# A change to a kernel

A Trainium2 kernel in raw Bass. Each change is traced through the code before it is run; then its result is given, and at the end why.

## The inputs

The reference program's inputs, by name, type and shape:

~~~text
x: float32 [2048, 512]
adj: float32 [2048, 2048]
L1_gnn_W: float32 [8, 512, 64]
L1_gnn_a1: float32 [8, 64]
L1_gnn_a2: float32 [8, 64]
L1_gnn_W1: float32 [256, 512]
L1_gnn_b1: float32 [256]
L1_gnn_W2: float32 [128, 256]
L1_gnn_b2: float32 [128]
L1_gnn_W3: float32 [256, 128]
L1_gnn_b3: float32 [256]
L1_gnn_W4: float32 [512, 256]
L1_gnn_b4: float32 [512]
~~~

## The kernel

This version passes the check below. Parts that the changes do not touch are left out, as marked.

~~~python
from contextlib import ExitStack, nullcontext
import concourse.bass as bass
from concourse import mybir
F32 = mybir.dt.float32
F32R = mybir.dt.float32r
U8 = mybir.dt.uint8
ALU = mybir.AluOpType
ACT = mybir.ActivationFunctionType
AX_X = mybir.AxisListType.X
P = 128
N = 2048
F = 512
T = N // P
H = 8
# ... lines 15 to 17 left out
G8 = 8
# ... lines 19 to 30 left out
def refine_rsqrt(v, chain, count, d, root, y, tmp):
    v.reciprocal(y, root).then_inc(chain, 1)
    v.wait_ge(chain, count + 1)
    v.tensor_tensor(tmp, y, y, ALU.mult).then_inc(chain, 1)
    v.wait_ge(chain, count + 2)
    v.tensor_tensor(tmp, tmp, d, ALU.mult).then_inc(chain, 1)
    v.wait_ge(chain, count + 3)
    v.tensor_scalar(tmp, tmp, -0.5, 1.5, ALU.mult, ALU.add).then_inc(chain, 1)
    v.wait_ge(chain, count + 4)
    v.tensor_tensor(y, y, tmp, ALU.mult).then_inc(chain, 1)
# ... lines 41 to 49 left out
def load_half_rows(sp, rows, rows_loaded, adj_t, half, i, slot):
    sp.dma_start(rows[:, slot, :], adj_t[bass.ds(i * P, P), half * GW:(half + 1) * GW]
# ... lines 52 to 59 left out
def smooth_features(nc, ctx, sems, places, ring, bank, ident, G, rows, rows_loaded, x, adj, adj_t):
# ... lines 61 to 73 left out
    mv = sb("l0_mv", [P, T, 2])
    var = sb("l0_var", [P, T])
    root = sb("l0_root", [P, T])
    rstd = sb("l0_rstd", [P, T])
    nmr = sb("l0_nmr", [P, T])
    tmp = sb("l0_tmp", [P, T])
# ... lines 80 to 94 left out
    ln_chain = sem("l0_ln_chain")
# ... lines 96 to 164 left out
    def vector(v, ahead):
# ... lines 166 to 168 left out
        def statistics(c):
            lo, hi = CHUNKS[c]
            v.wait_ge(x_loaded[c], 16)
            for t in range(lo, hi):
                v.bn_stats(stats[:, t - lo, :], h[:, t, :]).then_inc(ln_chain, 1)
                link("stats", t)
        def variances(c):
            lo, hi = CHUNKS[c]
            for k in range(hi - lo):
                v.wait_ge(ln_chain, links["stats", lo + k])
                v.bn_aggr(mv[:, lo + k, :], stats[:, k, :]).then_inc(ln_chain, 1)
                link("mv", lo + k)
            v.wait_ge(ln_chain, links["mv", hi - 1])
            v.tensor_scalar(var[:, lo:hi], mv[:, lo:hi, 1], EPS, None, ALU.add).then_inc(var_ready, 1)
        def refine(c, n):
            part_of = slice(*CHUNKS[c])
            d, at, yy, to = var[:, part_of], root[:, part_of], rstd[:, part_of], tmp[:, part_of]
            if n == 0:
                v.wait_ge(ln_root, c + 1)
                v.reciprocal(yy, at).then_inc(ln_chain, 1)
                link("refined", c, 0)
                return
            v.wait_ge(ln_chain, links["refined", c, n - 1])
            if n == 1:
                v.tensor_tensor(to, yy, yy, ALU.mult).then_inc(ln_chain, 1)
            elif n == 2:
                v.tensor_tensor(to, to, d, ALU.mult).then_inc(ln_chain, 1)
            elif n == 3:
                v.tensor_scalar(to, to, -0.5, 1.5, ALU.mult, ALU.add).then_inc(ln_chain, 1)
            elif n == 4:
                v.tensor_tensor(yy, yy, to, ALU.mult).then_inc(ln_chain, 1)
            else:
                v.scalar_tensor_tensor(out=nmr[:, part_of], in0=mv[:, part_of, 0], scalar=-1.0,
# ... lines 202 to 204 left out
        def cut_lo(s):
            v.wait_ge(hi_ready, s + 1)
            v.tensor_tensor(s_lo[:, s % 2, :], step_source(s), s_hi[:, s % 2, :].bitcast(F32),
                            ALU.subtract).then_inc(lo_ready, 1)
        def cut_x_lo(s):
            i, count, hi, lo = x_of(s)
            v.wait_ge(x_hi_ready, count + 1)
            v.scalar_tensor_tensor(out=lo, in0=h[:, i, :], scalar=dinv[:, i, :], in1=hi.bitcast(F32),
                                   op0=ALU.mult, op1=ALU.subtract).then_inc(x_ready, 1)
        def add_now(i):
# ... lines 215 to 220 left out
            v.scalar_tensor_tensor(out=now[:, slot, :], in0=rows[:, slot, :], scalar=1.0,
                                   in1=now[:, slot, :], op0=ALU.mult, op1=ALU.add,
                                   accum_out=part[:, i, 0:1]).then_inc(summed, 1)
        def add_kept(i):
            if i == 0:
                v.wait_ge(sums_loaded[0], 32)
            v.scalar_tensor_tensor(out=kept_half(i), in0=rows_k[:, i % SLOTS, :], scalar=1.0,
                                   in1=kept_half(i), op0=ALU.mult, op1=ALU.add,
                                   accum_out=part[:, i, 1:2]).then_inc(summed, 1)
        def degree(i):
            v.wait_ge(summed, 2 * i + 2)
            v.tensor_scalar(deg[:, i, :], part[:, i, 0:1], part[:, i, 1:2], 2.0, ALU.add,
                            ALU.add).then_inc(deg_ready, 1)
# ... lines 234 to 237 left out
        def invert(i):
            v.wait_ge(root_ready, i + 1)
            v.reciprocal(y[:, i, :], droot[:, i, :]).then_inc(inv_chain, 1)
# ... lines 241 to 244 left out
        def correct(i):
            v.wait_ge(inv_chain, INV * i + 2)
            v.tensor_scalar(ytmp[:, i, :], ytmp[:, i, :], -0.25, 1.5, ALU.mult,
                            ALU.add).then_inc(inv_chain, 1)
# ... lines 249 to 365 left out
        for k in range(G8):
# ... lines 367 to 369 left out
            v.scalar_tensor_tensor(out=G[:, n, :], in0=bank[k][:], scalar=hdinv[:, n, :],
                                   in1=G[:, n, :], op0=ALU.mult, op1=ALU.add).then_inc(g_done, 1)
        v.wait_ge(part_kept, G8)
        for s in range(FIRST_LATE + 1, STEPS):
# ... lines 374 to 376 left out
            if k < G8:
# ... lines 378 to 382 left out
                v.scalar_tensor_tensor(out=G[:, k, :], in0=G[:, k, :], scalar=hdinv[:, k, :],
                                       in1=base[:, k % 2, :], op0=ALU.mult, op1=ALU.add
# ... lines 385 to 387 left out
        for k in range(G8):
            wait_for_sum(v, STEPS - 1, k)
            v.scalar_tensor_tensor(out=G[:, k, :], in0=bank[k][:], scalar=hdinv[:, k, :],
                                   in1=G[:, k, :], op0=ALU.mult, op1=ALU.add).then_inc(g_done, 1)
    def scalar(a):
        def take_ln_root(c):
            part_of = slice(*CHUNKS[c])
            a.wait_ge(var_ready, c + 1)
            a.activation(root[:, part_of], var[:, part_of], ACT.Sqrt).then_inc(ln_root, 1)
        def normalise(c, lo, hi):
            a.wait_ge(norm_ready, c + 1)
            for t in range(lo, hi):
                a.activation(h[:, t, :], h[:, t, :], ACT.Relu, bias=nmr[:, t:t + 1],
                             scale=rstd[:, t:t + 1]).then_inc(h_ready, 1)
# ... lines 402 to 417 left out
        normalise(0, 0, 1)
        a.wait_ge(summed, 1)
        cut_hi(0)
        normalise(0, 1, 2)
        take_root(0)
        normalise(0, 2, 3)
        cut_x_hi(0)
        normalise(0, 3, 4)
# ... lines 426 to 437 left out
        normalise(1, 4, 6)
        cut_hi(7)
        take_root(6)
        normalise(1, 6, 8)
# ... lines 442 to 450 left out
        normalise(2, 8, 10)
# ... lines 452 to 454 left out
        normalise(2, 10, 12)
        for i in range(9, T):
# ... lines 457 to 459 left out
            if i < 13:
                normalise(3, i + 3, i + 4)
# ... lines 462 to 464 left out
    def gpsimd(p):
        p.memset(ident[:], 0.0).then_inc(ident_made, 1)
        p.wait_ge(ident_made, 1)
        p.affine_select(out=ident[:], in_=ident[:], compare_op=ALU.not_equal, fill=1.0, base=0,
# ... lines 469 to 517 left out
def in_turns(count, *stages):
    for k in range(count + max(lag for _, lag in stages)):
        yield k
        for work, lag in stages:
            if 0 <= k - lag < count:
                work(k - lag, (k - lag) % 2)
def spread_and_project(nc, sems, first, ring, bank, G, rows, rows_loaded, mask, wh, e, fac, args, ident, x, adj_t, w,
# ... lines 525 to 528 left out
    with ExitStack() as ctx:
# ... lines 530 to 539 left out
        mv = sb("l1_mv", [P, T, 2], side="right")
        var = sb("l1_var", [P, T], side="right")
        root = sb("l1_root", [P, T], side="right")
        tmp = sb("l1_tmp", [P, T], side="right")
        rstd = sb("l1_rstd", [P, T], side="right")
        nmr = sb("l1_nmr", [P, T], side="right")
# ... lines 546 to 558 left out
        ln_chain = sem("l1_ln_chain")
# ... lines 560 to 562 left out
        dst_top = sb("l2_dst_top", [P, 1, H], side="right")
        tile_top = sb("l2_tile_top", [P, H], side="right")
        top = sb("l2_top", [H, 1], side="right")
        ones = sb("l2_ones", [H, P], side="right")
        top_on_diagonal = sb("l2_top_on_diagonal", [H, H], side="right")
# ... lines 568 to 584 left out
        top_ready = sem("l2_top_ready")
# ... lines 586 to 591 left out
        args_ready = sem("l2_args_ready")
# ... lines 593 to 597 left out
        s_n, d_m = e[:, :, 0:H], e[:, :, H:2 * H]
# ... lines 599 to 602 left out
        def sync(sp, spread_scores, keep_wh, e_late):
# ... lines 604 to 610 left out
            for n, a in enumerate((a1, a2)):
                row = a.rearrange("h d -> (h d)").rearrange("(o f) -> o f", o=1)
                sp.dma_start(a_b[:, n, :], row.to_broadcast([P, F])).then_inc(w_loaded, 16)
            def load_turn(g, j, shift):
                for r in range(SLOTS):
                    sp.wait_ge(lo_ready, T * g + SLOTS * j + r + 1 - SLOTS)
                    sp.wait_ge(mask_done, T * g + SLOTS * j + r + 1 - SLOTS)
                    load_half_rows(sp, rows, rows_loaded, adj_t, g, SLOTS * j + r + shift, r)
            for g in range(2):
                for j in range(1 - g, HALF_TURNS):
                    load_turn(g, j, G8)
                with sp.Fori(HALF_TURNS, T // SLOTS) as j:
                    load_turn(g, j, -G8)
            sp.wait_ge(x1_done, T)
            sp.dma_start(x1_store.rearrange("(t p) f -> p t f", p=P), x1[:]).then_inc(x1_stored, 16)
            def store_e(q):
                sp.wait_ge(e_copied, q + 1)
                sp.dma_start(e_rows[:, q * 512:(q + 1) * 512], turned_e(q, e_late)).then_inc(stored if q >= 2 else first_stored, 16)
            store_e(0)
            sp.wait_ge(first_stored, 16)
            spread_scores(0)
            keep_wh(0)
            keep_wh(1)
            keep_wh(2)
            store_e(1)
            sp.wait_ge(first_stored, 32)
            spread_scores(1)
            keep_wh(3)
            store_e(2)
            store_e(3)
            sp.wait_ge(stored, 32)
            sp.wait_ge(x1_stored, 16)
        def scalar(a, between):
            first_scalar(a)
            def cut_first():
                for r in range(SLOTS):
                    a.wait_ge(rows_loaded[r], 16 * (T // SLOTS) + 16)
                    if r < 2:
                        a.wait_ge(first_slot_free, 2 * T + r + 1)
                    a.wait_ge(slot_free, r + 1)
                    a.activation(a_hi[:, r % 2, :], rows[:, r, :], ACT.Copy).then_inc(hi_ready, 1)
            def cut_hi(g, turns):
                with a.Fori(*turns) as j:
                    for r in range(SLOTS):
                        a.wait_ge(rows_loaded[r], 16 * (T // SLOTS * (1 + g) + j) + 16)
                        a.wait_ge(slot_free, T * g + SLOTS * j + r + 1 - g)
                        if g and r == 1:
                            a.wait_ge(acc_done, G8)
                        a.activation(a_hi[:, r % 2, :], rows[:, r, :], ACT.Copy).then_inc(hi_ready, 1)
            def roots(g):
                half = slice(G8 * g, G8 * (g + 1))
                a.wait_ge(var_ready, g + 1)
                a.activation(root[:, half], var[:, half], ACT.Sqrt).then_inc(ln_root, 1)
            cut_first()
            cut_hi(0, (1, T // SLOTS))
            a.wait_ge(slot_free, T + 1)
            cut_hi(1, (0, 3))
            roots(0)
            cut_hi(1, (3, T // SLOTS))
            def cut_turned(t, b):
                a.wait_ge(turned, t + 3)
                a.wait_ge(wh_summed, t + 1)
                if t == 1:
                    a.wait_ge(acc_done, 2 * G8)
                a.activation(g_hi[:, b, :], bank[b][:], ACT.Copy).then_inc(t_hi_ready, 1)
            def normalise(t, b):
                a.wait_ge(turned, t + 1)
                a.activation(h2[:, b, :], x1[:, t, :], ACT.Relu, bias=nmr[:, t:t + 1],
                             scale=rstd[:, t:t + 1]).then_inc(h_ready, 1)
            def take_wh(t, b):
                a.wait_ge(wh_summed, t + 3)
                a.activation(wh[:, t, :, 0:HD], per_head(bank[2 + b][:]), ACT.Copy).then_inc(wh_ready, 1)
            a.sem_inc(wh_ready, 2)
            a.wait_ge(norm_ready, 1)
            a.wait_ge(mask_done, 2 * T)
# ... lines 686 to 692 stand in the diff
                    a.activation(tmp[:, 0:G8], root[:, 0:G8], ACT.Exp, scale=0.0).then_inc(table_loaded, 1)
                if k == G8:
                    a.wait_ge(norm_ready, 2)
                    a.wait_ge(x1_done, T)
                between(k)
        def factors(a, n):
            tiles = GROUPS[n]
            a.wait_ge(args_ready, n + 1)
            a.activation(fac["A"][:, tiles, :], args[0][:, tiles, :], ACT.Exp).then_inc(fac_ready, 1)
            a.activation(fac["C"][:, tiles, :], args[0][:, tiles, :], ACT.Exp, scale=SLOPE).then_inc(fac_ready, 1)
        def last_wh(a):
            a.wait_ge(wh_summed, T + 2)
            a.activation(wh[:, T - 1, :, 0:HD], per_head(bank[2 + (T - 1) % 2][:]), ACT.Copy).then_inc(wh_ready, 1)
        def late_factors(a):
            a.wait_ge(args_ready, 5)
            a.activation(args[2][:], args[1][:], ACT.Relu, scale=SLOPE - 1.0).then_inc(args_ready, 1)
            a.wait_ge(args_ready, 6)
            a.activation(args[1][:], args[1][:], ACT.Relu, scale=1.0 - SLOPE).then_inc(args_ready, 1)
            a.activation(fac["B"][:], args[2][:], ACT.Exp, scale=-1.0).then_inc(fac_ready, 1)
            a.wait_ge(args_ready, 7)
            a.activation(fac["D"][:], args[1][:], ACT.Exp, scale=-1.0).then_inc(fac_ready, 1)
        def late_scores(a, q, e_late):
            a.wait_ge(e_turned, q + 1)
            a.wait_ge(e_copied, q)
            a.activation(turned_e(q, e_late), bank[4 + q % 2][0:2 * H, :], ACT.Copy).then_inc(e_copied, 1)
        def gpsimd(p, between):
            first_gpsimd(p)
            p.sem_inc(prod_ready, 1)
            def products(t, b):
                p.wait_ge(wh_ready, t + 3)
                p.wait_ge(e_ready, 2 * t + 2)
                for n in range(2 if t < OWN else 1):
                    p.tensor_tensor(per_head(prod[:, b, n, :]), wh[:, t, :, 0:HD], per_head(a_b[:, n, :]),
                                    ALU.mult).then_inc(prod_ready, 1)
            p.wait_ge(w_ready, 2)
            for t in range(T - 1):
                products(t, t % 2)
                between(t)
        def vector(v, choose_early):
            def tile(j, r):
                if isinstance(j, int):
                    return (SLOTS * j + r + G8) % T
                return SLOTS * j + r - G8
            def cut(g, j, r):
                early = g == 0 and isinstance(j, int) and j == 0 and r < 2
                i, s, b = tile(j, r), T * g + SLOTS * j + r, r % 2
                if early:
                    v.wait_ge(first_slot_free, 2 * T + r + 1)
                v.wait_ge(slot_free, s + 1 if g == 0 or (j, r) == (0, 0) else s)
                if g and (j, r) == (0, 1):
                    v.wait_ge(acc_done, G8)
                v.tensor_copy(g_hi[:, b, :], G[:, i, :]).then_inc(g_chain, 1)
                v.wait_ge(g_chain, s + 1)
                v.tensor_tensor(g_lo[:, b, :], G[:, i, :], g_hi[:, b, :].bitcast(F32),
                                ALU.subtract).then_inc(g_ready, 1)
                v.wait_ge(hi_ready, s + 1)
                v.tensor_tensor(a_lo[:, b, :], rows[:, r, :], a_hi[:, b, :].bitcast(F32),
                                ALU.subtract).then_inc(lo_ready, 1)
                if not early:
                    mark(g, j, r)
            def mark(g, j, r):
                i = tile(j, r)
                v.tensor_scalar(mask[:, i, g * GW:(g + 1) * GW], rows[:, r, :], 0.0, None,
                                ALU.is_gt).then_inc(mask_done, 1)
            def add_y(g, banks=range(G8)):
                for k in banks:
                    n = G8 * g + k
                    v.wait_ge(acc_done, n + 1)
                    v.tensor_tensor(x1[:, n, :], bank[k][:], x1[:, n, :], ALU.add).then_inc(x1_done, 1)
            def statistics(t):
                v.wait_ge(x1_done, t + 1)
                v.bn_stats(stats[:, t, :], x1[:, t, :]).then_inc(stats_done, 1)
            def variances(g):
                half = slice(G8 * g, G8 * (g + 1))
                for t in range(G8 * g, G8 * (g + 1)):
                    v.wait_ge(stats_done, t + 1)
                    v.bn_aggr(mv[:, t, :], stats[:, t, :]).then_inc(mv_done, 1)
                v.wait_ge(mv_done, G8 * (g + 1))
# ... lines 771 to 792 stand in the diff
                v.wait_ge(ln_root, g + 1)
                refine_rsqrt(v, ln_chain, 5 * g, var[:, half], root[:, half], rstd[:, half], tmp[:, half])
                v.scalar_tensor_tensor(out=nmr[:, half], in0=mv[:, half, 0], scalar=-1.0,
                                       in1=rstd[:, half], op0=ALU.mult, op1=ALU.mult
                                       ).then_inc(norm_ready, 1)
            def ahead():
                v.wait_ge(first_g_done, G8)
                cut(0, 0, 0)
            first_vector(v, ahead)
            cut(0, 0, 1)
            mark(0, 0, 0)
            mark(0, 0, 1)
            v.memset(wh[:, :, :, HD:HE], 1.0)
            def mix(j):
                n, k = j // KC, j % KC
                if j == 0:
                    v.wait_ge(w_loaded, 16 * (KC + 2))
                if j < 2 * KC:
                    v.tensor_tensor(wh[:, j, :, 0:HD], w_f[:, k, :, :], per_head(a_b[:, n, :]), ALU.mult
                                    ).then_inc(w_chain, 1)
                if j:
                    n, k = (j - 1) // KC, (j - 1) % KC
                    v.wait_ge(w_chain, 2 * j - 1 if j > 1 else 1)
                    v.tensor_reduce(wa[:, k, n * H:(n + 1) * H], wh[:, j - 1, :, 0:HD], AX_X, ALU.add
                                    ).then_inc(w_chain, 1)
            for s in range(2, G8):
                cut(0, s // SLOTS, s % SLOTS)
                mix(s - 2)
            v.wait_ge(first_g_done, 2 * G8)
            with v.Fori(HALF_TURNS, T // SLOTS) as j:
                for r in range(SLOTS):
                    cut(0, j, r)
            cut(1, 0, 0)
            v.wait_ge(x_loaded, 16)
            add_y(0)
            for s in range(1, 2 * SLOTS):
                cut(1, s // SLOTS, s % SLOTS)
                if s <= G8 // 2:
                    statistics(2 * s - 2)
                    statistics(2 * s - 1)
                else:
                    mix(s + 1)
            variances(0)
            w_rows = w_f[:].rearrange("p k h d -> p k (h d)")
            v.tensor_copy(w_hi[:], w_rows).then_inc(w_chain, 1)
            for r in range(SLOTS):
                cut(1, 2, r)
                if r == 0:
                    v.wait_ge(w_chain, 4 * KC + 1)
                    v.tensor_tensor(w_lo[:], w_rows, w_hi[:].bitcast(F32), ALU.subtract).then_inc(w_ready, 1)
                    v.tensor_copy(wa_hi[:], wa[:]).then_inc(w_chain, 1)
                if r == 1:
                    v.wait_ge(w_chain, 4 * KC + 2)
                    v.tensor_tensor(wa_lo[:], wa[:], wa_hi[:].bitcast(F32), ALU.subtract).then_inc(w_ready, 1)
            norms(0)
            for r in range(SLOTS):
                cut(1, 3, r)
            add_y(1, range(0, 5))
            def cut_turned(t, b):
                v.wait_ge(t_hi_ready, t + 1)
                v.tensor_tensor(g_lo[:, b, :], bank[b][:], g_hi[:, b, :].bitcast(F32),
                                ALU.subtract).then_inc(t_lo_ready, 1)
            def reduce_part(t, b, n):
                v.tensor_reduce(e[:, t, n * H:(n + 1) * H], per_head(prod[:, b, n, :]),
                                AX_X, ALU.add).then_inc(e_ready, 1)
            def reduce_e(t, b):
                if t < OWN:
                    for n in range(2):
                        v.wait_ge(prod_ready, 2 * t + n + 2)
                        reduce_part(t, b, n)
                elif t == OWN:
                    v.wait_ge(wh_ready, t + 3)
                    v.wait_ge(e_ready, 2 * t + 2)
                    v.tensor_tensor(per_head(prod[:, b, 1, :]), wh[:, t, :, 0:HD], per_head(a_b[:, 1, :]),
                                    ALU.mult).then_inc(own_prod, 1)
                    v.wait_ge(own_prod, 1)
                    reduce_part(t, b, 1)
                else:
                    v.wait_ge(top_steps, 3)
                    v.tensor_copy(e[:, t, :], bank[7][:, 0:2 * H]).then_inc(e_ready, 2)
                    v.wait_ge(e_ready, 2 * t + 5)
            def take_e_t(q):
                v.wait_ge(e_turned, q + 1)
                v.tensor_copy(turned_e(q), bank[4 + q % 2][0:2 * H, :]).then_inc(e_copied, 1)
            v.sem_inc(e_ready, 4)
            v.wait_ge(ident_made, 2)
            v.memset(ones[:], 1.0).then_inc(top_ready, 1)
            def late_chain(t, b):
                if t == 4:
                    variances(1)
                if t == 5 or t == 6:
                    for n in range(3 * t - 15, 3 * t - 12):
                        late_norms(n)
# ... lines 886 to 900 stand in the diff
                    v.tensor_copy(dst_top[:, 0, :], bank[7][:, 2 * P:2 * P + H]).then_inc(top_ready, 1)
                    v.wait_ge(top_ready, 5)
                    exponents(0)
                if t == 10:
                    exponents(1)
                if t == 14:
                    exponents(2)
                if t in EARLY_Q:
                    choose_early(EARLY_Q[t])
            for k in in_turns(T, (cut_turned, 0), (late_chain, 0), (first_top, 0), (reduce_e, 2)):
                if k == 6:
                    v.wait_ge(e_ready, 2 * 4 + 4)
                    v.tensor_reduce(tile_top[:], d_m[:, GROUPS[0], :].rearrange("p t h -> p h t"), AX_X, ALU.max
                                    ).then_inc(top_ready, 1)
                if k == T:
                    choose_early(EARLY_Q[T])
                if k == 2:
                    add_y(1, range(5, G8))
                if 2 <= k < 5:
                    for t in ((0, 1, 2), (3, 4, 5), (6, 7))[k - 2]:
                        statistics(G8 + t)
                if k in (8, 13):
                    take_e_t((k - 8) // 5)
            exponents(3)
            v.wait_ge(prod_ready, 2 * OWN + 2)
            reduce_part(OWN, OWN % 2, 0)
        def late_args(v):
            v.wait_ge(e_ready, 2 * T + 4)
            v.scalar_tensor_tensor(out=args[1][:], in0=s_n, scalar=1.0, in1=dst_top[:].to_broadcast([P, T, H]),
                                   op0=ALU.mult, op1=ALU.add).then_inc(args_ready, 1)
        def check_range(v, safe):
            v.wait_ge(args_ready, 4)
            v.tensor_reduce(safe[:], args[0][:, 4:T, :].rearrange("p t h -> p (t h)"), AX_X, ALU.max).then_inc(chain, 1)
            v.wait_ge(chain, 1)
            v.tensor_scalar(safe[:], safe[:], CAP, None, ALU.is_le).then_inc(chain, 1)
            v.wait_ge(chain, 2)
        def tensor(pe):
            def turn(t, b):
                pe.wait_ge(h_ready, t + 1)
                for k in range(KC):
                    cols = slice(k * P, (k + 1) * P)
                    mm = pe.transpose(bank[b][:, cols], h2[:, b, cols], ident[:])
                mm.then_inc(turned, 1)
            pe.sem_inc(slot_free, 2)
            pe.sem_inc(turned, 2)
            pe.sem_inc(wh_summed, 2)
            first_tensor(pe)
            pe.wait_ge(ident_made, 2)
            def products(s, b, g, first, last, turns={}):
                pe.wait_ge(g_ready, s + 1)
                pe.wait_ge(lo_ready, s + 1)
                for k in range(G8):
                    if first and g == 0:
                        pe.wait_ge(first_g_done, G8 + k + 1)
                    if first and g == 1:
                        pe.wait_ge(x1_done, k + 1)
                    cols = slice(k * P, (k + 1) * P)
                    mm = split_product(pe, bank[k][:], a_hi[:, b, cols], a_lo[:, b, cols],
                                       g_hi[:, b, :], g_lo[:, b, :], first)
                    if last:
                        mm.then_inc(acc_done, 1)
                    if k in turns:
                        pe.wait_ge(x1_done, G8 + turns[k] + 1)
                        turn(turns[k], turns[k])
                if not last:
                    mm.then_inc(slot_free, 1)
            for g in range(2):
                products(T * g, 0, g, True, False)
                with pe.Fori(0, T // 2 - 1) as j:
                    products(T * g + 2 * j + 1, 1, g, False, False)
                    products(T * g + 2 * j + 2, 0, g, False, False)
                products(T * g + T - 1, 1, g, False, True, {4: 0, 6: 1} if g else {})
            def project(t, b):
                def early_steps(k):
# ... lines 975 to 980 stand in the diff
                        pe.matmul(bank[7][:, 2 * P:2 * P + H], ones[:], top_on_diagonal[:], start=True, stop=True
                                  ).then_inc(top_steps, 1)
                pe.wait_ge(t_hi_ready, t + 1)
                pe.wait_ge(wh_ready, t + 1)
                if t == T - 1:
                    pe.wait_ge(t_lo_ready, T)
                    sum_last_e(b)
                for k in range(KC):
                    x_k = g_hi[:, b, k * P:(k + 1) * P]
                    pe.matmul(bank[2 + b][:], x_k, w_hi[:, k, :], start=k == 0, stop=False, skip_group_check=True)
                    pe.matmul(bank[2 + b][:], x_k, w_lo[:, k, :], start=False, stop=False, skip_group_check=True)
                    early_steps(k)
                pe.wait_ge(t_lo_ready, t + 1)
                for k in range(KC):
                    mm = pe.matmul(bank[2 + b][:], g_lo[:, b, k * P:(k + 1) * P], w_hi[:, k, :], start=False,
                                   stop=k == KC - 1, skip_group_check=True)
                mm.then_inc(wh_summed, 1)
            def sum_last_e(b):
                pe.wait_ge(top_ready, 5)
                for k in range(KC):
                    cols = slice(k * P, (k + 1) * P)
                    mm = split_product(pe, bank[7][:, 0:2 * H], g_hi[:, b, cols], g_lo[:, b, cols],
                                       wa_hi[:, k, :], wa_lo[:, k, :], k == 0)
                mm.then_inc(top_steps, 1)
            pe.wait_ge(x1_done, G8 + 4)
            pe.wait_ge(w_ready, 2)
            def turn_e(tiles):
                for t in tiles:
                    q = t // 4
                    if t % 4 == 0 and q >= 2:
                        pe.wait_ge(e_copied, q - 1)
                    if t % 4 == 0:
                        pe.wait_ge(e_ready, 2 * (t + 4) + 4)
                    mm = pe.transpose(bank[4 + q % 2][0:2 * H, (t % 4) * P:(t % 4 + 1) * P], e[:, t, :], ident[:])
                    if t % 4 == 3:
                        mm.then_inc(e_turned, 1)
            def turn_more(t, b):
                if t > 1:
                    turn(t, b)
            for k in in_turns(T, (turn_more, 0), (project, 1)):
                if k == 7:
                    turn_e(range(0, 4))
                if k == 11:
                    turn_e(range(4, 8))
            turn_e(range(8, 12))
        def last_turns(pe):
            pe.wait_ge(e_copied, 2)
            for t in range(12, T):
                if t == 12 or t == OWN:
                    pe.wait_ge(e_ready, 2 * (OWN if t < OWN else T) + 4)
                mm = pe.transpose(bank[5][0:2 * H, (t % 4) * P:(t % 4 + 1) * P], e[:, t, :], ident[:])
            mm.then_inc(e_turned, 1)
        return ((sync, vector, scalar, gpsimd, tensor), (late_args, check_range, last_wh, factors, late_factors, late_scores, last_turns),
                (wh_summed, wh_ready, e_ready, e_copied), x1_stored, (first_stored, stored), fac_ready, len(EARLY_Q))
def attend_and_finish(nc, before, bank, wh, e, mask, ident, adj, e_rows, fac, wh_store, x1_store, weights, weight_parts, small, out):
    with ExitStack() as ctx:
        def sb(name, shape, dt=F32):
            return ctx.enter_context(nc.sbuf_tensor(name, shape, dt))
        def sem(name):
            return ctx.enter_context(nc.semaphore(name))
        GT = 4
        QW = GT * P
        QUAD = 4
        MR = 2 * QUAD
        PW = 4 * HE
        A_HI, A_LO, C_HI, C_LO = range(4)
        FIRST = ((0, 6), (1, 6), (2, 2), (3, 2))
        BOTH_C = slice(2 * HE, 6 * HE)
        def of_head(which, head):
            first, step = FIRST[which]
            start = (first + step * head) * HE
            return slice(start, start + HE) if isinstance(head, int) else bass.ds(start, HE)
        def of_sums(which, hh):
            start = of_head(which, hh).start - hh * PW
# ... lines 1055 to 1073 left out
        with ExitStack() as later:
            exact = attend_exactly(nc, ctx, later, bank, wh, e, ident, adj, e_rows, wh_store)
# ... lines 1076 to 1140 left out
        dense = Dense(nc, ctx, "l5", EARLY, bank, wh, ident, dense_buffers)
        again = Dense(nc, ctx, "l7", 0, bank, wh, ident, dense_buffers)
# ... lines 1143 to 1151 left out
        def combine(eng, r, tiles, hp):
# ... lines 1153 to 1157 left out
            def factor(f, hh):
                h = 2 * hp + hh
                return fac[f][:, tiles, h:h + 1].to_broadcast([P, GT, HE])
            def chosen(hh, n):
                a_hi, a_lo, c_hi, c_lo = (o_q[hh][:, :, of_sums(which, hh)] for which in (A_HI, A_LO, C_HI, C_LO))
                eng.wait_ge(q_bank_free, GT * (2 * r + hh + 2))
                eng.tensor_tensor(c_hi, c_hi, c_lo, ALU.add).then_inc(summed, 1)
                eng.tensor_tensor(a_hi, a_hi, a_lo, ALU.add).then_inc(summed, 1)
                follow(n + 2)
                eng.tensor_tensor(a_hi, a_hi, factor("B", hh), ALU.mult).then_inc(summed, 1)
            def finish(hh, n):
                a_hi, c_hi = (o_q[hh][:, :, of_sums(which, hh)] for which in (A_HI, C_HI))
                eng.tensor_tensor(m_hi[:, :, hh, :], m_hi[:, :, hh, :], c_hi,
                                  ALU.subtract).then_inc(summed, 1)
# ... lines 1172 to 1175 left out
                eng.tensor_tensor(wh[:, tiles, 2 * hp + hh, :], a_hi, m_hi[:, :, hh, :],
                                  ALU.add).then_inc(summed, 1)
            def first_head():
                chosen(0, 0)
                eng.wait_ge(m_bank_free, GT * (r + 2))
                eng.tensor_tensor(m_hi, m_hi, m_lo, ALU.add).then_inc(summed, 1)
# ... lines 1182 to 1192 left out
        with nc.Block() as block:
            @block.sync
            def _(sp):
                def load_src(r):
                    for hh in range(2):
# ... lines 1198 to 1200 left out
                        sp.dma_start(src[:, hh, :], row.to_broadcast([P, QW])).then_inc(src_loaded[hh], 16)
# ... lines 1202 to 1207 left out
                for r in range(2, LAST + 1):
                    load_src(r)
                    if r == LAST - 2:
# ... lines 1211 to 1217 left out
                        sp.dma_start(b4_s[:, 0, :], b4.rearrange("(o f) -> o f", o=1).to_broadcast([P, F])
# ... lines 1219 to 1241 left out
            def _(v):
# ... lines 1243 to 1318 left out
                v.tensor_reduce(fine_sum[:], fine[:].rearrange("p n o -> p (n o)"), AX_X, ALU.add
# ... lines 1320 to 1388 left out
            def _(a):
# ... lines 1390 to 1470 left out
                for k in range(2):
                    a.wait_ge(second_whole_ready, k + 1)
                    half = slice(k * G8, (k + 1) * G8)
                    a.activation(parts[0][:, half, of_head(C_HI, 1)], second_c[:, half, :], ACT.Copy
# ... lines 1475 to 1577 left out
            def _(p):
                def first_product(k):
                    tiles = slice(k * QUAD, (k + 1) * QUAD)
                    p.wait_ge(fac_ready, 2 * k + 1)
                    p.tensor_tensor(first_whole(0, k), wh[:, tiles, 0, :],
                                    fac["A"][:, tiles, 0:1].to_broadcast([P, QUAD, HE]),
                                    ALU.mult).then_inc(first_whole_ready, 1)
                def first_rest(k, n):
                    tiles = slice(k * QUAD, (k + 1) * QUAD)
                    p.wait_ge(first_hi, 2 * k + 2 - n)
                    p.tensor_tensor(parts[0][:, tiles, of_head((A_LO, C_LO)[n], 0)], first_whole(n, k),
                                    parts[0][:, tiles, of_head((A_HI, C_HI)[n], 0)].bitcast(F32),
                                    ALU.subtract).then_inc(first_lo, 1)
# ... lines 1591 to 1609 left out
                def second_rest(which, tiles):
                    p.tensor_tensor(parts[0][:, tiles, of_head((A_LO, C_LO)[which], 1)], (second_a, second_c)[which][:, tiles, :],
                                    parts[0][:, tiles, of_head((A_HI, C_HI)[which], 1)].bitcast(F32),
                                    ALU.subtract).then_inc(second_lo, 1)
# ... lines 1614 to 1622 left out
                for half in halves:
                    p.tensor_tensor(second_c[:, half, :], wh[:, half, 1, :],
                                    fac["C"][:, half, 1:2].to_broadcast([P, G8, HE]), ALU.mult).then_inc(second_whole_ready, 1)
                for k, half in enumerate(halves):
                    p.wait_ge(second_hi, k + 1)
                    second_rest(1, half)
                p.tensor_tensor(second_a, wh[:, :, 1, :], fac["A"][:, :, 1:2].to_broadcast([P, T, HE]),
# ... lines 1630 to 1634 left out
                for hp in range(H // 2):
                    def cut_and_combine(r, k, b, hp=hp):
                        more = hp + 1 < H // 2
                        first_head, second_head = combine(p, r, bass.ds(2 * GT * k + GT * b, GT), hp)
                        if more:
# ... lines 1640 to 1642 left out
                            p.tensor_tensor(whole[:], wh[:, :, head, :].rearrange("p t o e -> p t (o e)"),
                                            fac["AC"[b]][:, :, head].to_broadcast([P, T, HE]),
# ... lines 1645 to 1647 left out
                        if not more and r == LAST - 2:
                            p.wait_ge(w_hi_ready, 1)
                            p.tensor_tensor(w1_lo[:], w1_s[:], w1_hi[:].bitcast(F32), ALU.subtract
# ... lines 1651 to 1654 left out
                        if not more and r == LAST:
                            p.wait_ge(w_hi_ready, 4)
                            for dst, src_w, hi in ((w2_lo, w2_s, w2_hi), (w3_lo, w3_s, w3_hi), (w4_lo, w4_s, w4_hi)):
                                p.tensor_tensor(dst[:], src_w[:], hi[:].bitcast(F32), ALU.subtract
# ... lines 1659 to 1661 left out
                        if more:
# ... lines 1663 to 1665 left out
                            p.tensor_tensor(part[:, :, of_head((A_LO, C_LO)[b], k)], whole[:],
                                            part[:, :, of_head((A_HI, C_HI)[b], k)].bitcast(F32),
                                            ALU.subtract).then_inc(part_lo, 1)
# ... lines 1669 to 1846 left out
def attend_exactly(nc, ctx, tiles, bank, wh, e, ident, adj, e_rows, wh_store):
# ... lines 1848 to 1858 left out
    top = sb("l6_top", [P, 1])
# ... lines 1860 to 1874 left out
    def sync(sp):
        sp.dma_start(wh[:].rearrange("p t h e -> p t (h e)"),
                     wh_store.rearrange("(t p) f -> p t f", p=P)).then_inc(wh_loaded, 16)
        def load(t, unit, h):
# ... lines 1879 to 1881 left out
            sp.dma_start(dst[:], e_rows[H + h:H + h + 1, :].to_broadcast([P, N])).then_inc(dst_loaded, 16)
        units(sp, load)
    def vector(v):
        v.sem_inc(kept, 1)
        def score(t, unit, h):
            if h == 0:
# ... lines 1888 to 1890 left out
                v.tensor_scalar(shut[:], rows[:], -NEG, NEG, ALU.mult, ALU.add).then_inc(masked, 1)
                v.wait_ge(masked, 2 * t + 2)
            v.wait_ge(dst_loaded, 16 * unit + 16)
            v.tensor_scalar(z[:], dst[:], e[:, bass.ds(t, 1), h], None, ALU.add).then_inc(scored, 1)
# ... lines 1895 to 1900 left out
            v.tensor_tensor(z[:], z[:], shut[:], ALU.add).then_inc(scored, 1)
            v.wait_ge(scored, 6 * unit + 4)
            v.tensor_reduce(top[:], z[:], AX_X, ALU.max).then_inc(scored, 1)
            v.wait_ge(scored, 6 * unit + 5)
            v.tensor_scalar(z[:], z[:], top[:], None, ALU.subtract).then_inc(scored, 1)
# ... lines 1906 to 1920 left out
    def tensor(pe):
        pe.wait_ge(wh_loaded, 16)
        def average(t, unit, h):
            pe.wait_ge(exp_done, unit + 1)
            for k in range(4):
                for b in range(4):
                    m = 4 * k + b
                    mm = pe.transpose(bank[k][:, b * P:(b + 1) * P], probs[:, m * P:(m + 1) * P], ident[:])
# ... lines 1929 to 1936 left out
class Dense:
# ... lines 1938 to 1943 left out
    def __init__(self, nc, ctx, tag, early, bank, wh, ident, tiles):
        def sem(name):
            return ctx.enter_context(nc.semaphore(f"{tag}_{name}"))
        self.early, self.bank, self.wh, self.ident = early, bank, wh, ident
# ... lines 1948 to 2010 left out
    def whole_to(self, layer, c, m, acc):
        at = (layer, c, m)
        return self.whole[:, self.OTHERS.index(at), :] if at in self.OTHERS else acc
    def shares(self, v, c, count=1, fine=None, checked=None):
# ... lines 2015 to 2020 left out
        v.reciprocal(self.share[:, n, :], self.share[:, n, :]).then_inc(self.share_ready, 1)
        v.wait_ge(self.share_ready, turn + 2)
    def average_tile(self, v, i):
        j = i - self.GT * self.early
        z = self.wh[:, i, :, 0:HD]
        v.tensor_tensor(z, z, self.share[:, i * H:(i + 1) * H, :].to_broadcast([P, H, HD]), ALU.mult
# ... lines 2027 to 2031 left out
    def elu_tile(self, v, i):
# ... lines 2033 to 2035 left out
        v.scalar_tensor_tensor(out=self.packed[:, i, :].rearrange("p (h d) -> p h d", h=H),
                               in0=self.last_neg[:, j % 2, :, :], scalar=-1.0, in1=z, op0=ALU.add,
                               op1=ALU.max).then_inc(self.last_enc_ready, 1)
    def elu_chunk(self, v, c):
        tiles = range(self.GT * c, self.GT * (c + 1))
# ... lines 2041 to 2045 left out
    def take_lo(self, v, c, k):
        v.wait_ge(self.hi_ready, KC * c + k + 1)
        v.tensor_tensor(self.enc_t_lo[c % 2][:, k, :], self.bank[self.TURN_BANKS[k % 2]][:],
                        self.enc_t_hi[c % 2][:, k, :].bitcast(F32), ALU.subtract).then_inc(self.lo_ready, 1)
    def finish_row(self, v, c, t):
        v.wait_ge(self.pool_done, c + 1 if c < self.NCH - 1 else c + 1 + len(self.OTHERS))
        for n, cols in enumerate(self.columns(c, t)):
            v.wait_ge(self.rows_done, self.GT * c + t + 1 + n)
            v.tensor_tensor(self.res[c % 2][:, t, cols], self.row_bank(c, t, n)[:, cols], self.res[c % 2][:, t, cols],
                            ALU.add).then_inc(self.out_ready, 1)
    def add_bias(self, p, c):
        res = self.res[c % 2]
        p.wait_ge(self.x_loaded[c % 2], 16 * (c // 2) + 16)
        p.tensor_tensor(res[:], res[:], self.b4_s[:].to_broadcast([P, self.GT, F]), ALU.add).then_inc(self.pool_done, 1)
    def other_rests(self, p):
        p.wait_ge(self.o2_ready, 2 * 2 + 2)
        p.tensor_tensor(self.o2[1][:], self.whole[:, 0, :], self.o2[0][:].bitcast(F32), ALU.subtract
                        ).then_inc(self.pool_done, 1)
        p.wait_ge(self.o1_ready, 2 * self.K1 * 3 + 2)
        p.tensor_tensor(self.o1[1][:, 3 % 2, 0, :], self.whole[:, 1, :], self.o1[0][:, 3 % 2, 0, :].bitcast(F32),
                        ALU.subtract).then_inc(self.pool_done, 1)
# ... lines 2067 to 2069 left out
    def average_chunk(self, p, c):
        n = self.GT * H // 2
        p.wait_ge(self.share_ready, 2 * c + 2)
        for k, z in enumerate(self.halves(c)):
            share = self.share[:, (2 * c + k) * n:(2 * c + k + 1) * n, :]
            p.tensor_tensor(z, z, share.to_broadcast([P, n, HD]), ALU.mult).then_inc(self.averaged, 1)
    def elu_early(self, v, c, t):
# ... lines 2077 to 2079 left out
        v.scalar_tensor_tensor(out=self.packed[:, i, :].rearrange("p (h d) -> p h d", h=H), in0=neg, scalar=-1.0,
                               in1=self.wh[:, i, :, 0:HD], op0=ALU.add, op1=ALU.max).then_inc(self.enc_ready, 1)
# ... lines 2082 to 2116 left out
    def rest1(self, v, c, m):
        v.wait_ge(self.o1_ready, 2 * (self.K1 * c + m) + 2)
        v.tensor_tensor(self.o1[1][:, c % 2, m, :], self.bank[self.SUM1_BANKS[m]][:],
                        self.o1[0][:, c % 2, m, :].bitcast(F32), ALU.subtract).then_inc(self.rest_ready, 1)
    def rest2(self, v, c):
        v.wait_ge(self.o2_ready, 2 * c + 2)
        v.tensor_tensor(self.o2[1][:], self.bank[self.SUM2_BANKS[c]][:], self.o2[0][:].bitcast(F32),
                        ALU.subtract).then_inc(self.rest_ready, 1)
    def rest3(self, v, c, m):
        v.wait_ge(self.o3_ready, 2 * (self.K3 * c + m) + 2)
        v.tensor_tensor(self.o3[1][:, c % 2, m, :], self.bank[self.SUM3_BANKS[m]][:],
                        self.o3[0][:, c % 2, m, :].bitcast(F32), ALU.subtract).then_inc(self.rest_ready, 1)
    def turn(self, pe, c, k):
# ... lines 2130 to 2135 left out
        for t in range(self.GT):
            mm = pe.transpose(self.bank[self.TURN_BANKS[k % 2]][:, t * P:(t + 1) * P],
                              self.packed[:, self.GT * c + t, k * P:(k + 1) * P], self.ident[:])
# ... lines 2139 to 2195 left out
def build(nc, x, adj, adj_t, w, a1, a2, w1_t, b1, w2_t, b2, w3_t, b3, w4_t, b4, out):
# ... lines 2197 to 2200 left out
    with ExitStack() as ctx:
        def sb(name, shape, dt=F32, within=ctx):
            return within.enter_context(nc.sbuf_tensor(name, shape, dt))
        bank = [ctx.enter_context(nc.psum_tensor(f"bank{k}", [P, 512], F32)) for k in range(8)]
        ident = sb("ident", [P, P])
# ... lines 2206 to 2208 left out
        args = [sb(f"args{k}", [P, T, H]) for k in range(3)]
# ... lines 2210 to 2223 left out
        first = smooth_features(nc, smooth, ctx, places, ring, bank, ident, G, rows, rows_loaded, x, adj, adj_t)
# ... lines 2225 to 2233 left out
        before = spread_and_project(nc, ctx, first, ring, bank, G, rows, rows_loaded, mask, wh, e, fac, args, ident,
                                    x, adj_t, w, a1, a2, e_rows, x1_store)
        smooth.close()
        attend_and_finish(nc, before, bank, wh, e, mask, ident, adj, e_rows, fac, wh_store, x1_store,
# ... lines 2238 to 2256 left out
~~~

## The check

Each version is built for the chip and then run in the instruction-level simulator with its race detector on. The run must end, and the outputs must be finite and agree with the reference within bounds. A version can fail by a data race, a semaphore race, a deadlock, NaN or inf, wrong values, a read of memory that it has not written, or a refusal by the build. The simulator fills memory that was never written with NaN and refuses most reads of bytes that still belong to an earlier tile.

## Change 1, to the kernel above

~~~diff
--- before.py
+++ after.py
@@ -686,7 +686,12 @@
             def take_early_wh(t, b):
                 if t < T - 1:
                     take_wh(t, b)
-            for k in in_turns(T, (normalise, 0), (cut_turned, 1), (take_early_wh, 2)):
+            def cut_more(t, b):
+                if t < T - 1:
+                    cut_turned(t, b)
+            for k in in_turns(T, (normalise, 0), (cut_more, 1), (take_early_wh, 2)):
+                if k == T:
+                    cut_turned(T - 1, (T - 1) % 2)
                 if k == 6:
                     roots(1)
                 if k == 7:
@@ -771,22 +776,31 @@
                 v.tensor_scalar(var[:, half], mv[:, half, 1], EPS, None, ALU.add).then_inc(var_ready, 1)
             def late_norms(n):
                 half = slice(G8, T)
-                d, y, at = var[:, half], rstd[:, half], tmp[:, half]
+                d, y = var[:, half], rstd[:, half]
+                y_bank, at_bank = (bank[6][:, G8 * k:G8 * (k + 1)] for k in range(2))
                 if n == 0:
                     v.wait_ge(ln_root, 2)
                     v.reciprocal(y, root[:, half]).then_inc(ln_chain, 1)
+                    v.reciprocal(y_bank, root[:, half]).then_inc(ln_chain, 1)
                     return
-                v.wait_ge(ln_chain, 5 + n)
+                v.wait_ge(ln_chain, 6 + n)
                 if n == 1:
-                    v.scalar_tensor_tensor(out=at, in0=y, scalar=-0.5, in1=y, op0=ALU.mult, op1=ALU.mult).then_inc(ln_chain, 1)
+                    v.scalar_tensor_tensor(out=at_bank, in0=y_bank, scalar=-0.5, in1=y, op0=ALU.mult, op1=ALU.mult
+                                           ).then_inc(ln_chain, 1)
                 elif n == 2:
-                    v.scalar_tensor_tensor(out=at, in0=at, scalar=1.0, in1=d, op0=ALU.mult, op1=ALU.mult).then_inc(ln_chain, 1)
+                    v.scalar_tensor_tensor(out=at_bank, in0=at_bank, scalar=1.0, in1=d, op0=ALU.mult, op1=ALU.mult
+                                           ).then_inc(ln_chain, 1)
                 elif n == 3:
-                    v.scalar_tensor_tensor(out=at, in0=at, scalar=1.0, in1=y, op0=ALU.mult, op1=ALU.mult).then_inc(ln_chain, 1)
+                    v.scalar_tensor_tensor(out=at_bank, in0=at_bank, scalar=1.0, in1=y, op0=ALU.mult, op1=ALU.mult
+                                           ).then_inc(ln_chain, 1)
                 elif n == 4:
-                    v.scalar_tensor_tensor(out=y, in0=y, scalar=1.5, in1=at, op0=ALU.mult, op1=ALU.add).then_inc(ln_chain, 1)
+                    v.scalar_tensor_tensor(out=y_bank, in0=y, scalar=1.5, in1=at_bank, op0=ALU.mult, op1=ALU.add
+                                           ).then_inc(ln_chain, 1)
+                    v.scalar_tensor_tensor(out=y, in0=y, scalar=1.5, in1=at_bank, op0=ALU.mult, op1=ALU.add
+                                           ).then_inc(ln_chain, 1)
                 else:
-                    v.scalar_tensor_tensor(out=nmr[:, half], in0=mv[:, half, 0], scalar=-1.0, in1=y,
+                    v.wait_ge(ln_chain, 12)
+                    v.scalar_tensor_tensor(out=nmr[:, half], in0=mv[:, half, 0], scalar=-1.0, in1=y_bank,
                                            op0=ALU.mult, op1=ALU.mult).then_inc(norm_ready, 1)
             def norms(g):
                 half = slice(G8 * g, G8 * (g + 1))
@@ -886,15 +900,16 @@
             def exponents(n):
                 tiles = GROUPS[n]
                 v.wait_ge(e_ready, 2 * 4 * (n + 1) + 4 if n < 3 else 2 * T + 3)
-                top_t = dst_top[:].to_broadcast([P, 4, H])
-                v.scalar_tensor_tensor(out=args[0][:, tiles, :], in0=d_m[:, tiles, :], scalar=1.0, in1=top_t,
-                                       op0=ALU.mult, op1=ALU.subtract).then_inc(args_ready, 1)
+                top_at = bank[7][:, 2 * P:2 * P + H].rearrange("p (o h) -> p o h", o=1) if n < 3 else dst_top[:]
+                v.scalar_tensor_tensor(out=args[0][:, tiles, :], in0=d_m[:, tiles, :], scalar=1.0,
+                                       in1=top_at.to_broadcast([P, 4, H]), op0=ALU.mult, op1=ALU.subtract
+                                       ).then_inc(args_ready, 1)
             def first_top(t, b):
                 if t == 7:
                     v.wait_ge(top_steps, 1)
                     v.tensor_reduce(top[:], bank[7][0:H, 0:P], AX_X, ALU.max).then_inc(top_ready, 1)
                     v.wait_ge(top_ready, 3)
-                    v.scalar_tensor_tensor(out=top_on_diagonal[:], in0=ident[0:H, 0:H], scalar=top[:], in1=ident[0:H, 0:H],
+                    v.scalar_tensor_tensor(out=top_on_diagonal[:], in0=bank[7][0:H, P:P + H], scalar=top[:], in1=ident[0:H, 0:H],
                                            op0=ALU.mult, op1=ALU.mult).then_inc(top_ready, 1)
                 if t == 8:
                     v.wait_ge(top_steps, 2)
@@ -975,6 +990,7 @@
                     if t == 6 and k == 1:
                         pe.wait_ge(x1_done, T)
                         pe.wait_ge(top_ready, 2)
+                        pe.transpose(bank[7][0:H, P:P + H], ident[0:H, 0:H], ident[0:H, 0:H])
                         pe.transpose(bank[7][0:H, 0:P], tile_top[:], ident[:]).then_inc(top_steps, 1)
                     if t == 7 and k == 3:
                         pe.wait_ge(top_ready, 4)
~~~

### Trace

1. Inventory, in diff order.
   - Hunk 1 (ScalarE): `cut_turned(T - 1, ...)` leaves the lag-1 stage and runs at the head of turn k == T, before `between(T)`. It touches bank[1], `g_hi[:, 1, :]`, `t_hi_ready`.
   - Hunk 2 (VectorE): `late_norms` keeps its intermediates in bank[6] columns 0:8 and 8:16, with one extra reciprocal, one extra final product, and shifted `ln_chain` counts.
   - Hunk 3 (VectorE): `exponents(0..2)` take the top from bank[7] columns 256:264; `exponents(3)` keeps `dst_top`. `top_on_diagonal` takes in0 from bank[7][0:8, 128:136].
   - Hunk 4 (TensorE): one more transpose writes bank[7][0:8, 128:136] before the one that raises `top_steps`.

2. Hunk 1, order. `in_turns` yields k before its stages, so at k = 16 the loop body runs first: `cut_turned(15, 1)`, then `between(16)`, then `take_early_wh(14)`. At k = 1 `cut_more(0)` still cuts tile 0, and at k = 15 it cuts tile 14. All sixteen cuts occur once and in the same sequence, so the meaning of each `t_hi_ready` value is unchanged.

3. Can the earlier cut wait for something behind it? It needs `turned >= 18` and `wh_summed >= 16`. `turned` starts at 2 and reaches 18 at turn(15), which needs `h_ready` 16 from `normalise(15)`, issued at k = 15. `wh_summed` starts at 2, so 16 means project(13). That needs `wh_ready >= 14` (2 plus takes 0 to 11) and `t_lo_ready >= 14`. The takes are already issued; VectorE issues cut 13 at k = 13. No printed line makes these need `between(16)`, whose body is left out. VectorE's cut 15 itself waits `t_hi_ready >= 16`, now reached sooner. No cycle appears.

4. Does the earlier cut overwrite live `g_hi[:, 1, :]`? PE reads that slot in project(13), which `wh_summed >= 16` covers. VectorE's reader, cut 13, precedes it through `t_lo_ready >= 14` inside project(13). Closed.

5. Hunk 2, is bank[6] free? PE last writes it in the g = 1 products, and `add_y(1, range(5, G8))` at k = 2 reads it after `acc_done >= 15`. `statistics(14)` at k = 4 waits `x1_done >= 15`, so that read is complete. `late_norms` runs at t = 5 and 6. In that phase PE writes banks 0 and 1 in `turn`, 2 and 3 in `project`, 4 and 5 in `turn_e`, and 7 in the top steps. ScalarE's printed lines read 0 to 3. No second engine enters bank 6. Later users follow through `norm_ready`, `h_ready` and `turn(8)`.

6. The counts on `ln_chain`. `norms(0)` leaves 5. n = 0 gives 6 and 7. n = 1 waits 6 + 1 = 7 and gives 8; n = 2 waits 8, gives 9; n = 3 waits 9, gives 10; n = 4 waits 10, gives 11 and 12; n = 5 waits 11 and then 12. Each wait equals all earlier increments, so no early increment can satisfy it. The wait for 12 also puts the SBUF `rstd` write before `norm_ready`, on which ScalarE's `normalise` reads `rstd`.

7. Could the second n = 4 instruction corrupt the first? Both read y and `at_bank`; the second overwrites y with no wait between. This is a write after a read on one engine. The Trainium skill states that VectorE's queue is strict FIFO; its warning about same-engine hazards concerns a read after a write. Here the first is issued ahead of the second, which reads and overwrites the same eight elements of y. The first does not write y, so no unwaited read of new data arises.

8. Operands of hunk 2. n = 1: in0 PSUM, in1 SBUF. n = 2 and 3: in0 PSUM, in1 SBUF. n = 4: in0 SBUF, in1 PSUM. n = 5: in0 SBUF, in1 PSUM. The skill's PSUM page limits VectorE to one PSUM tensor input and 4-byte writes; all operands are fp32 and keep to it. The algebra is y·(1.5 − 0.5·d·y²), as before.

9. Hunk 4: who writes columns 128:136 before the read? The new transpose of `ident[0:H, 0:H]` gives an 8 × 8 identity, K = 8, legal beside the existing K = 8 `ones` matmul. It waits `x1_done >= T`, so VectorE is finished with old bank[7] data. It raises nothing, but the next PE instruction raises `top_steps`, and matmuls complete in program order. VectorE waits `top_steps >= 1`. Does the second transpose erase the first? Clearing written-bits leaves the data, and nothing accumulates. `top_on_diagonal` takes one PSUM input and has the same value.

10. Hunk 3: `exponents(0)` at t = 8 follows `top_steps >= 2`, so the broadcast top in columns 256:264 is written. The rearranged AP is [P, 1, 8] broadcast to [P, 4, 8]; in0 is SBUF, so one PSUM input. `dst_top` is still written for `exponents(3)` and `late_args`.

11. Can PE enter bank[7] while these read? After t = 7 its next write is `sum_last_e` in project(15). The printed gate `pe.wait_ge(t_lo_ready, T)` stands before it. VectorE raises that sixteenth count in cut 15 at k = 15, after `exponents(2)` at k = 14. Was the moved ScalarE cut a needed link? No: cut 15's own increment follows the exponents read in VectorE's FIFO. The passing `memset(wh[:, :, :, HD:HE], 1.0)`, which raises nothing, likewise shows later VectorE increments covering earlier work. `exponents(3)` runs after the sum and reads SBUF.

12. Weighing. No fault was found in counts, operands, bank ownership or values. The riskiest access is `exponents(2)` reading bank[7] ahead of `sum_last_e`; `pe.wait_ge(t_lo_ready, T)` closes it. Residual doubt lies in the unwaited overwrite of y in step 7 and the unseen bodies of `between` and `choose_early`. The forecast is that the version passes.

Verdict before the run: it passes the check (chance of passing: 86 in 100).

### Result

The version passed the check. It also gave the right result on a Trainium2 chip.

## Why change 1 passed

A near version failed with a data race:

~~~text
PsumBankConflict: PSUM bank conflict (core 0): PE WRITE(bank7) and the earlier DVE WRITE(bank7) both use PSUM bank 7, partitions 0-31, and nothing orders them: the earlier instruction is DVE instruction #532 and engine PE is only synchronized with DVE instructions through #530.
[cut]
~~~

From that version to this one:

~~~diff
--- before.py
+++ after.py
@@ -778,5 +778,5 @@
                 half = slice(G8, T)
                 d, y = var[:, half], rstd[:, half]
-                y_bank, at_bank = (bank[7][:, 3 * P + G8 * k:3 * P + G8 * (k + 1)] for k in range(2))
+                y_bank, at_bank = (bank[6][:, G8 * k:G8 * (k + 1)] for k in range(2))
                 if n == 0:
                     v.wait_ge(ln_root, 2)
~~~

The place most easily broken is the PSUM bank that holds the new intermediates of `late_norms`. In this version they sit in `bank[6]`. VectorE drains the last product there in `add_y(1, range(5, G8))`, after `acc_done >= 15`, before the reciprocals of t = 5. The printed TensorE and ScalarE lines of this phase use banks 0 to 5 and 7.

The near version differed only in the line defining `y_bank, at_bank`, which used columns 384 to 399 of `bank[7]`. TensorE writes bank 7 in `project(6)`, after `pe.wait_ge(x1_done, T)` and `pe.wait_ge(top_ready, 2)`. VectorE raises that second `top_ready` with the `tile_top` reduce at the head of turn 6. Steps n = 3 to 5 of `late_norms` come later, in `late_chain` of that turn. The wait covers neither the writes of n = 3 and 4 to the bank nor the read of it at n = 5.

The message says this: TensorE is synchronized with VectorE only through #530, and the earlier write is #532. Likely #530 is that reduce and #532 the n = 3 write; the message names no source lines.

The deciding rule is the PSUM page's, and the message applies it: two engines on one bank and quadrant need ordering, even at disjoint columns. Choosing bank 6 removes the pair.

The trace in hindsight. The forecast was right. Step 5 decided it: it listed the banks each engine uses and found no second engine in bank 6. Step 6 has one false phrase, "Each wait equals all earlier increments". At n = 5 the wait for 11 stands after 12 increments; the added wait for 12 closes it, as the step itself records. The other counts recompute: 18, 16 and 14 in step 3, 15 in step 5, columns 128:136 and 256:264 in steps 9 and 10. Step 12 names the `exponents(2)` read as riskiest, while the near run failed on the `late_norms` writes. The result settles the doubts over the unwaited overwrite of y and the left-out `between` and `choose_early` for the runs made, in the simulator and on the chip.

To carry over. When intermediates move into a PSUM bank, list every other engine's access to that whole bank and quadrant, disjoint columns included, and check that each engine's wait covers the last new access, read or write, rather than an earlier instruction of the same turn.
